# Moving transposed-stack copies to ScalarE as 32-bit words, using router indices directly, splitting one expert fewer before the routed loop, and precomputing weight addresses in the tail

A Trainium2 kernel in raw Bass, reviewed for correctness before it was run.

## The reference

~~~python
import numpy as np
import jax
import jax.numpy as jnp
def _softmax(x, axis=-1):
    return jax.nn.softmax(x, axis=axis)
def _gelu(x):
    return jax.nn.gelu(x, approximate=True)
def _silu(x):
    return jax.nn.silu(x)
def _sigmoid(x):
    return jax.nn.sigmoid(x)
def _layernorm(x, axis=-1, eps=1e-05):
    m = jnp.mean(x, axis=axis, keepdims=True)
    v = jnp.var(x, axis=axis, keepdims=True)
    return (x - m) / jnp.sqrt(v + eps)
def _scatter_add(tgt, idx, src, axis=0):
    return tgt.at[idx].add(src)
def _segment_sum(src, seg, n):
    return jax.ops.segment_sum(src, seg, n)
kernel_name = 'mk_seq_postln_d1_jaxref_r4_c0cd9e'
def setup_inputs(seed: int=0):
    np.random.seed(seed)
    _w = jnp.asarray
    def _L0_attn_setup():
        import jax, jax.numpy as jnp
        import numpy as np
        DIM = 256
        N_HEADS = 16
        HEAD_DIM = DIM // N_HEADS
        B, T = (2, 512)
        ROPE_THETA = 32.0
        EPS = 1e-06
        def precompute_freqs_1d(dim, seq_len, theta):
            freqs = theta ** (-jnp.arange(0, dim, 2, dtype=jnp.float32) / dim)
            t = jnp.arange(seq_len, dtype=jnp.float32)
            ang = t[:, None] * freqs[None, :]
            return (jnp.cos(ang), jnp.sin(ang))
        def _rms_norm(t, w):
            var = jnp.mean(t * t, axis=-1, keepdims=True)
            return t * jax.lax.rsqrt(var + EPS) * w
        def _rope(q, k, cos, sin):
            cos = cos[None, None]
            sin = sin[None, None]
            q1, q2 = jnp.split(q, 2, axis=-1)
            k1, k2 = jnp.split(k, 2, axis=-1)
            q_out = jnp.concatenate([q1 * cos - q2 * sin, q2 * cos + q1 * sin], axis=-1)
            k_out = jnp.concatenate([k1 * cos - k2 * sin, k2 * cos + k1 * sin], axis=-1)
            return (q_out, k_out)
        key = jax.random.key(seed)
        k1, k2, k3, k4, k5 = jax.random.split(key, 5)
        x = jax.random.normal(k1, (B, T, DIM), dtype=jnp.float32)
        w_qkv = jax.random.normal(k2, (3 * DIM, DIM), dtype=jnp.float32) * DIM ** (-0.5)
        w_proj = jax.random.normal(k3, (DIM, DIM), dtype=jnp.float32) * DIM ** (-0.5)
        q_norm_w = 1.0 + 0.1 * jax.random.normal(k4, (HEAD_DIM,), dtype=jnp.float32)
        k_norm_w = 1.0 + 0.1 * jax.random.normal(k5, (HEAD_DIM,), dtype=jnp.float32)
        return {'x': x, 'w_qkv': w_qkv, 'w_proj': w_proj, 'q_norm_w': q_norm_w, 'k_norm_w': k_norm_w}
    _L0_attn_in = _L0_attn_setup()
    def _L0_ffn_setup():
        import jax, jax.numpy as jnp
        import numpy as np
        D, H, O, E, TOPK = (256, 1024, 256, 8, 2)
        B, S = (4, 256)
        key = jax.random.key(seed)
        ks = jax.random.split(key, 12)
        std = 0.02
        return {'hidden_states': jax.random.normal(ks[0], (B, S, D), dtype=jnp.float32), 'norm_weight': jnp.ones((D,), dtype=jnp.float32), 'router_w': jax.random.normal(ks[1], (E, D), dtype=jnp.float32) * std, 'sw1': jax.random.normal(ks[2], (D, H), dtype=jnp.float32) * (1.0 / np.sqrt(D)), 'sb1': jnp.zeros((H,), dtype=jnp.float32), 'sw2': jax.random.normal(ks[3], (H, O), dtype=jnp.float32) * (1.0 / np.sqrt(H)), 'sb2': jnp.zeros((O,), dtype=jnp.float32), 'ew1': jax.random.normal(ks[4], (E, D, H), dtype=jnp.float32) * (1.0 / np.sqrt(D)), 'eb1': jnp.zeros((E, H), dtype=jnp.float32), 'ew2': jax.random.normal(ks[5], (E, H, O), dtype=jnp.float32) * (1.0 / np.sqrt(H)), 'eb2': jnp.zeros((E, O), dtype=jnp.float32)}
    _L0_ffn_in = _L0_ffn_setup()
    _d = {'L0_attn_x': _L0_attn_in['x'], 'L0_attn_w_qkv': _L0_attn_in['w_qkv'], 'L0_attn_w_proj': _L0_attn_in['w_proj'], 'L0_attn_q_norm_w': _L0_attn_in['q_norm_w'], 'L0_attn_k_norm_w': _L0_attn_in['k_norm_w'], 'L0_ffn_norm_weight': _L0_ffn_in['norm_weight'], 'L0_ffn_router_w': _L0_ffn_in['router_w'], 'L0_ffn_sw1': _L0_ffn_in['sw1'], 'L0_ffn_sb1': _L0_ffn_in['sb1'], 'L0_ffn_sw2': _L0_ffn_in['sw2'], 'L0_ffn_sb2': _L0_ffn_in['sb2'], 'L0_ffn_ew1': _L0_ffn_in['ew1'], 'L0_ffn_eb1': _L0_ffn_in['eb1'], 'L0_ffn_ew2': _L0_ffn_in['ew2'], 'L0_ffn_eb2': _L0_ffn_in['eb2']}
    _x0 = _d['L0_attn_x']
    _d['L0_attn_x'] = jax.random.normal(jax.random.fold_in(jax.random.key(seed), 1), (8, 512, 256), dtype=_x0.dtype)
    del _x0
    return _d
def reference(L0_attn_x, L0_attn_w_qkv, L0_attn_w_proj, L0_attn_q_norm_w, L0_attn_k_norm_w, L0_ffn_norm_weight, L0_ffn_router_w, L0_ffn_sw1, L0_ffn_sb1, L0_ffn_sw2, L0_ffn_sb2, L0_ffn_ew1, L0_ffn_eb1, L0_ffn_ew2, L0_ffn_eb2):
    def _L0_attn_ref(x, w_qkv, w_proj, q_norm_w, k_norm_w):
        import jax, jax.numpy as jnp
        import numpy as np
        DIM = 256
        N_HEADS = 16
        HEAD_DIM = DIM // N_HEADS
        B, T = (2, 512)
        ROPE_THETA = 32.0
        EPS = 1e-06
        def precompute_freqs_1d(dim, seq_len, theta):
            freqs = theta ** (-jnp.arange(0, dim, 2, dtype=jnp.float32) / dim)
            t = jnp.arange(seq_len, dtype=jnp.float32)
            ang = t[:, None] * freqs[None, :]
            return (jnp.cos(ang), jnp.sin(ang))
        def _rms_norm(t, w):
            var = jnp.mean(t * t, axis=-1, keepdims=True)
            return t * jax.lax.rsqrt(var + EPS) * w
        def _rope(q, k, cos, sin):
            cos = cos[None, None]
            sin = sin[None, None]
            q1, q2 = jnp.split(q, 2, axis=-1)
            k1, k2 = jnp.split(k, 2, axis=-1)
            q_out = jnp.concatenate([q1 * cos - q2 * sin, q2 * cos + q1 * sin], axis=-1)
            k_out = jnp.concatenate([k1 * cos - k2 * sin, k2 * cos + k1 * sin], axis=-1)
            return (q_out, k_out)
        Bc, Tc, C = x.shape
        scale = HEAD_DIM ** (-0.5)
        qkv = x @ w_qkv.T
        qkv = qkv.reshape(Bc, Tc, 3, N_HEADS, HEAD_DIM).transpose(2, 0, 3, 1, 4)
        q, k, v = (qkv[0], qkv[1], qkv[2])
        q = _rms_norm(q, q_norm_w)
        k = _rms_norm(k, k_norm_w)
        cos, sin = precompute_freqs_1d(HEAD_DIM, Tc, ROPE_THETA)
        q, k = _rope(q, k, cos, sin)
        attn = jnp.einsum('bhqd,bhkd->bhqk', q, k) * scale
        causal = jnp.triu(jnp.ones((Tc, Tc), dtype=bool), k=1)
        attn = jnp.where(causal, -jnp.inf, attn)
        attn = jax.nn.softmax(attn, axis=-1)
        out = jnp.einsum('bhqk,bhkd->bhqd', attn, v)
        out = out.transpose(0, 2, 1, 3).reshape(Bc, Tc, C)
        return out @ w_proj.T
    def _L0_ffn_ref(hidden_states, norm_weight, router_w, sw1, sb1, sw2, sb2, ew1, eb1, ew2, eb2):
        import jax, jax.numpy as jnp
        import numpy as np
        D, H, O, E, TOPK = (256, 1024, 256, 8, 2)
        B, S = (4, 256)
        b, s, d = hidden_states.shape
        var = jnp.mean(jnp.square(hidden_states), axis=-1, keepdims=True)
        normed = hidden_states * jax.lax.rsqrt(var + 1e-08) * norm_weight
        shared = jnp.maximum(normed @ sw1 + sb1, 0.0) @ sw2 + sb2
        flat = normed.reshape(-1, d)
        T = flat.shape[0]
        probs = jax.nn.sigmoid(flat @ router_w.T)
        scores, idx = jax.lax.top_k(probs, TOPK)
        w = scores / (jnp.sum(scores, axis=-1, keepdims=True) + 1e-06)
        comb = jnp.zeros((T, E), dtype=flat.dtype)
        comb = comb.at[jnp.arange(T)[:, None], idx].add(w)
        h = jnp.maximum(jnp.einsum('td,edh->teh', flat, ew1) + eb1[None, :, :], 0.0)
        eo = jnp.einsum('teh,eho->teo', h, ew2) + eb2[None, :, :]
        routed = jnp.einsum('teo,te->to', eo, comb)
        return shared + routed.reshape(b, s, -1)
    x = L0_attn_x
    x = _layernorm(x + _L0_attn_ref(x, L0_attn_w_qkv, L0_attn_w_proj, L0_attn_q_norm_w, L0_attn_k_norm_w), axis=-1)
    x = _layernorm(x + _L0_ffn_ref(x, L0_ffn_norm_weight, L0_ffn_router_w, L0_ffn_sw1, L0_ffn_sb1, L0_ffn_sw2, L0_ffn_sb2, L0_ffn_ew1, L0_ffn_eb1, L0_ffn_ew2, L0_ffn_eb2), axis=-1)
    return x
_drawn_inputs = setup_inputs
def setup_inputs(seed=0):
    import zlib
    import numpy as np
    out = dict(_drawn_inputs(seed))
    spreads = {'L0_ffn_norm_weight': (1.0, 0.2),
     'L0_ffn_sb1': (0.0, 0.1),
     'L0_ffn_sb2': (0.0, 0.1),
     'L0_ffn_eb1': (0.0, 0.1),
     'L0_ffn_eb2': (0.0, 0.1)}
    factors = {}
    for name, (base, spread) in spreads.items():
        noise = np.random.default_rng([zlib.crc32(name.encode()), seed]).standard_normal(out[name].shape)
        drawn = base * np.exp(spread * noise) if base else spread * noise
        out[name] = jnp.asarray(drawn.astype(out[name].dtype))
    for name, factor in factors.items():
        out[name] = (out[name] * factor).astype(out[name].dtype)
    return out
~~~

## The kernel before

This version passed the check below.

Parts that the change does not touch are left out, as marked.

~~~python
from contextlib import ExitStack
import numpy as np
import concourse.bass as bass
from concourse import mybir
ALU = mybir.AluOpType
ACT = mybir.ActivationFunctionType
AX = mybir.AxisListType
F32 = mybir.dt.float32
F16 = mybir.dt.float16
BF16 = mybir.dt.bfloat16
I32 = mybir.dt.int32
U32 = mybir.dt.uint32
P = 128
NB, T, D = 8, 512, 256
NH, HD = 16, 16
NT = T // P
DC = D // P
NTOK = NB * T
NTILE = NTOK // P
ROPE_THETA = 32.0
RMS_EPS = 1e-6
LN_EPS = 1e-5
FFN_EPS = 1e-8
ATT_SCALE = HD ** -0.5
WS = 16.0
RS = 64.0
SEG = (0, 640, 1024, 512)
PW = 1280
NE, H = 8, 1024
HC = H // P
SHARED = NE
TT = 256
REGION = NTOK + TT
TOPK = 2
N_SHARED = NTOK // TT
N_EARLY = 6
N_LATE = N_SHARED - N_EARLY
N_ROUTED = (TOPK * NTOK) // TT + NE - 1
N_TILES = N_ROUTED + N_LATE
R_LAST = N_ROUTED - 1
N_FULL = (TOPK * NTOK) // TT
N_SEG = 2 * NE
LOOP_END = N_FULL - 4
TB_OPS = 31
CH = H
EW = 4 * 2 * CH
SPARE = NE * REGION
N_ROWS = SPARE + (NE - 1) * TT
N_CHUNKS = 4 * (NE + 1)
ROW = 2 * D + 16
# ... lines 51 to 59 left out
NPOS = 20
QK = (-28, -24, -20, -16)
ROPE = (-27, -23, -19, -15)
ROOT = (-21, -13)
REFINE = (-20, -12)
MORE_WEIGHTS = -24
QN = (-20, -18, -12, -10)
TR = (-14, -10, -6, -2)
V = (-12, 2)
AV = (6, 11, 16, 21)
NAT = (24, 26, 28, 30)
SPLIT_A = (27, 31)
AT = (32, 36)
PROJ = (34, 38)
NORMS = (35, 39)
XN_ROWS = (38, 43)
XN_ROWS_LAST = (37, 41)
XN = (42, 48)
LG = (52,)
WEIGH = (54,)
RANK = (56,)
SCATTER = (58, 59, 61, 63)
SCATTER_2 = (64, 66, 67, 68)
STORE = (39, 43)
STORE_XT = (43, 49)
SPLIT_X = (-33,)
LOAD_XIN = (20,)
LOAD_XT = (-51,)
UNITS = tuple(range(NPOS))
CHUNK_AT = 6
CHUNK_GAP = 9
LATE_E = 3
EARLY_IN = 153
TABLE = NPOS * (NB - 1) + 57
EARLY_AT = (161, 164, 166, 168, 170, 172, 176, 178, 178, 180, 182, 185, 188, 192,
            197, 198, 199, 200, 201, 202, 203, 204, 205, 206)
G_FIRST, G_LAST = -40, 209
OPENING = {
    QK: ((-40, -39, -38, -37), (-2, -1, 3, 5)),
    ROPE: ((-40, -39, -36, -35), (-1, 0, 4, 6)),
    ROOT: ((-38, -34), (1, 7)),
# ... lines 101 to 114 left out
DISPATCHED = sorted(((c, t, k) for c in range(NB) for t in range(len(SCATTER)) for k in range(TOPK)),
# ... lines 116 to 118 left out
CHUNKS = tuple(range(4 * LATE_E)) + tuple(range(4 * NE, N_CHUNKS))
N_RAW = N_CHUNKS - len(CHUNKS)
# ... lines 121 to 130 left out
EARLY = tuple(zip(EARLY_AT, early_order()))
# ... lines 132 to 136 left out
DEEP = 6
SPREAD = ("E0", "L0 E1", "L1 E2", "L2 E3", "L3 E4", "L4 E5", "L5", "L6", "L7", "L8 L9")
assert len(SPREAD) == N_LATE
JOBS = [(int(j[1:]), None) if j[0] == "E" else (N_EARLY + int(j[1:]), N_ROUTED + int(j[1:]))
# ... lines 141 to 156 left out
BANKS = {
# ... lines 158 to 171 left out
NTH = bank_order()
def program(nc, a, S, keep):
    with ExitStack() as ctx:
        def sb(name, shape, dt):
            return ctx.enter_context(nc.sbuf_tensor(name, shape, dt))
        def ps(name, cols):
            return ctx.enter_context(nc.psum_tensor(name, [P, cols], F32))
# ... lines 179 to 228 left out
        ffn_nw = sb("ffn_nw", [P, D], F32)
        io_i = sb("io_i", [P, N_ROUTED + N_SHARED], I32)
        rcp = sb("rcp", [P, NT, NH], F32)
        st6 = sb("st6", [P, NT, 6], F32)
        mv = sb("mv", [P, NT, 2], F32)
        vv = sb("vv", [P, NT, 7], F32)
        lg = sb("lg", [P, NT, NE], F32)
        mx = sb("mx", [P, NT, 8], F32)
        ix = sb("ix", [P, NT, 8], U32)
        ixf = sb("ixf", [P, NT, 2], F32)
        oh = sb("oh", [P, NT, 2, NE], F32)
        mh = sb("mh", [P, NT, NE], F16)
        msum = keep["msum"]
        ex = sb("ex", [P, NT, 2], F32)
        pr = sb("pr", [P, NT, 2], F32)
        pr1 = sb("pr1", [P, NT, 2], F32)
        tot = sb("tot", [P, NT, 2], F32)
        sl = sb("sl", [P, NT, NE], F32)
        slm = sb("slm", [P, NT, 2, NE], F32)
# ... lines 248 to 253 left out
    with ExitStack() as ctx:
        def sb(name, shape, dt):
            return ctx.enter_context(nc.sbuf_tensor(name, shape, dt))
        def ps(name, cols):
            return ctx.enter_context(nc.psum_tensor(name, [P, cols], F32))
# ... lines 259 to 268 left out
        with ExitStack() as once:
            def scratch(name, shape, dt):
                return once.enter_context(nc.sbuf_tensor(name, shape, dt))
# ... lines 272 to 312 left out
        tr = [ps(f"tr{i}", 512) for i in range(2)]
        def qk_bank(c, t):
            if c == 0:
                return slots[t // 2][:, (t % 2) * 2 * D:(t % 2 + 1) * 2 * D]
            return (mb, pv_bank, ma, ma)[t][:, 0:2 * D] if c == 1 else ma[:, 0:2 * D]
        def halves(n):
            if n in (2, 3):
                return prob[:, 1, n - 2, 0:1024].bitcast(F16).rearrange("p (k h d) -> p k h d", k=2, h=NH)
            return nat[:, n % 2]
        def rotated(n):
            return prob[:, 1, n, 0:2 * D] if n in (2, 3) else rsum[:, n % 2, :]
        def qk_copy(n):
            return raw[:, 1, n, :] if n < NT else qk_raw[:, n % 2, :]
        def squares(n):
            return raw[:, 0, n, :] if n < NT else sq[:]
        def steps(step):
            for g in range(G_FIRST, G_LAST + 1):
                step(g)
        def routed_split(eng, step, split):
            step(0, 0, 0)
            step(0, 1, 1)
            with eng.Fori(1, N_RAW // 2) as h:
                for par in range(2):
# ... lines 336 to 353 left out
        with nc.Block() as block:
            @block.sync
            def _(sp):
# ... lines 357 to 375 left out
                for k in range(NE - 1):
                    sp.dma_start(a["xg_rows"][SPARE + k * TT:SPARE + (k + 1) * TT, :].rearrange("(j p) d -> p j d", p=P),
                                 blank[:].broadcast_to([P, 2, ROW])).then_inc(S("spare_zeroed"), 16)
                sp.wait_ge(S("w_lo"), 4)
                load_chunk(0)
# ... lines 381 to 386 left out
                def store_turned(c, u):
                    s = 2 * c + u
                    sp.wait_ge(S("mc_free"), NTH["xn", c, u] + 1)
                    sp.dma_start(a["xnT_rows"][s * P:(s + 1) * P, :],
                                 xnT[:, u].rearrange("p k j q -> p (k j q)")).then_inc(S(f"xnT_stored{u}"), 16)
                def load_shared_weights():
                    for u in range(2):
                        sp.wait_ge(S(f"chunk_stored{u}"), 16 * (len(CHUNKS) // 2))
                    sp.dma_start(wts_s[:].rearrange("p (c f) -> p c f", c=4),
                                 a["w_split"][4 * NE * P:4 * (NE + 1) * P, :].rearrange("(c p) f -> p c f", p=P)
                                 ).then_inc(S("shared_in"), 16)
                    sp.wait_ge(S("tk_done"), NT * NB)
                    sp.wait_ge(S("v_done"), 2 * NB)
                    sp.dma_start(b1[:], a["b1"]).then_inc(S("b1_in"), 16)
                    sp.dma_start(b2s[:], a["b2all"][NE, :].partition_broadcast(P)).then_inc(S("b2s_in"), 16)
                def load_expert(e):
                    if e == 0:
                        sp.wait_ge(S("pv_done"), 4 * NB)
# ... lines 405 to 408 left out
                                 a["w_split"][4 * e * P:4 * (e + 1) * P, :].rearrange("(c p) f -> p c f", p=P)
                                 ).then_inc(S("experts_in"), 16)
                def step(g):
                    for c, u in due(STORE, g):
                        store_rows(c, u)
                    for c, u in due(STORE_XT, g):
                        store_turned(c, u)
                    if g == EARLY_IN:
                        load_shared_weights()
                    if g in (163, 181, 191):
                        load_expert((163, 181, 191).index(g))
                    for k in chunk_due(g - 2):
                        sp.wait_ge(S("chunk_lo"), k + 1)
                        sp.dma_start(a["w_split"][CHUNKS[k] * P:(CHUNKS[k] + 1) * P, :], chunk_hl[:, k % 2, :]
                                     ).then_inc(S(f"chunk_stored{k % 2}"), 16)
                        if k + 2 < len(CHUNKS):
                            load_chunk(k + 2)
                    for c, _ in due(LOAD_XIN, g):
                        if c >= 1:
                            sp.wait_ge(S("y0_done"), 4 * c)
# ... lines 429 to 436 left out
                for e in range(NE):
                    row = sp.value_load(keep["ends"][0:1, e:e + 1], min_val=0, max_val=SPARE - TT)
                    sp.dma_start(a["xg_rows"][bass.ds(row, TT), :].rearrange("(j p) d -> p j d", p=P),
                                 blank[:].broadcast_to([P, 2, ROW])).then_inc(S("ends_zeroed"), 16)
                sp.wait_ge(S("ends_zeroed"), 16 * NE)
                sp.wait_ge(S("spare_zeroed"), 16 * (NE - 1))
# ... lines 443 to 506 left out
            def _(pool):
# ... lines 508 to 527 left out
                pool.iota(line_i[:], pattern=[[0, 1]], base=1, channel_multiplier=1).then_inc(S("tagged"), 1)
                pool.memset(xnh[:, :, :, 2 * D:ROW], 0.0).then_inc(S("tagged"), 1)
                for t in range(NT):
                    pool.memset(tile_f[:, t:t + 1], float(P * t)).then_inc(S("tagged"), 1)
# ... lines 532 to 535 left out
                pool.tensor_copy(xnh[:, :, :, 2 * D + 1:2 * D + 2].rearrange("p b t o -> p (b t) o"),
                                 line_i[:].unsqueeze(1).broadcast_to([P, 2 * NT, 1])).then_inc(S("tagged"), 1)
                hd2 = HD // 2
                def swap(n):
# ... lines 540 to 551 left out
                                       stab[:, t, :, hd2:HD].unsqueeze(2).broadcast_to([P, 2, NH, hd2]),
                                       ALU.mult).then_inc(S("swap_done"), 1)
                def nat_high(n):
                    pool.wait_ge(S("qn_done"), n + 1)
                    pool.wait_ge(S("tk_done"), n - 1)
                    pool.tensor_copy(nat[:, n % 2, :, :, 0:HD].rearrange("p k h d -> p (k h) d"),
                                     qn[:, n % 2, :].rearrange("p (h d) -> p h d", d=HD)).then_inc(S("nat_hi"), 1)
                def nat_twice(n):
                    pool.wait_ge(S("nat_lo"), n + 1)
                    q, k = halves(n)[:, 0], halves(n)[:, 1]
                    pool.tensor_copy(q[:, :, 2 * HD:4 * HD], q[:, :, 0:2 * HD]).then_inc(S("nat_ready"), 1)
                    pool.tensor_copy(k[:, :, 2 * HD:4 * HD].rearrange("p h (s d) -> p h s d", s=2),
                                     k[:, :, 0:2 * HD].rearrange("p h (s d) -> p h s d", s=2)[:, :, ::-1, :]
                                     ).then_inc(S("nat_ready"), 1)
                def norms(c, u):
                    k = 2 * c + u + 1
                    v = [vv[:, pair(u), i] for i in range(6)]
                    pool.wait_ge(S("var_ready"), k)
                    pool.tensor_tensor(v[1], v[0], mhalf[:], ALU.pow).then_inc(S("norm_steps"), 1)
                    pool.wait_ge(S("norm_steps"), 4 * k - 3)
                    pool.wait_ge(S("mean_neg"), k)
                    pool.tensor_tensor(vv[:, pair(u), 6], v[1], mv[:, pair(u), 0], ALU.mult).then_inc(S("shift_made"), 1)
# ... lines 574 to 578 left out
                    pool.wait_ge(S("norm_steps"), 4 * k)
                    pool.tensor_tensor(v[5], v[4], mhalf[:], ALU.pow).then_inc(S("norms_ready"), 1)
                def scatter(c, t, k):
                    if k == 0 and t == 0:
                        pool.wait_ge(S("slots_ready"), c + 1)
                        if c >= 2:
                            pool.wait_ge(S(f"scattered{c % 2}"), 16 * TOPK * NT * (c // 2))
                        pool.tensor_scalar(xnh[:, c % 2, :, 2 * D], tile_f[:], float(T * c), None, ALU.add
                                           ).then_inc(S("tagged"), 1)
                        pool.wait_ge(S("tagged"), c + NT + 5)
                    pool.indirect_dma_start(
                        a["xg_rows"], bass.IndirectOffsetOnAxis(ap=sl_i[:, c % 2, t, k:k + 1], axis=0),
                        xnh[:, c % 2, t, :], None).then_inc(S(f"scattered{c % 2}"), 16)
                def known(i):
                    h, par, slot = i // 2, i % 2, i % 4
                    if i == 0:
                        pool.wait_ge(S("tb"), TB_OPS + 1)
                    pool.wait_ge(S(f"gathered{par}"), (h + 1) * 16)
                    if i >= 4:
# ... lines 598 to 669 left out
            def _(act):
                nc.scalar.preload_act_table_set("natural_log_exp_and_others")
                w = 3 * D
                act.wait_ge(S("wqkv_in"), 16)
                act.activation(wqkv[:, 0, :, 0:2 * D], stage[:, :, 0:2 * D], ACT.Copy, scale=WS).then_inc(S("w_hi"), 1)
                act.wait_ge(S("xT_loaded"), 16)
                act.activation(xTh[:, 0, 0, :, :], xTf[:, :, :], ACT.Copy).then_inc(S("xT_hi"), 1)
                act.wait_ge(S("wproj_in"), 48)
                act.activation(wqkv[:, 0, :, 2 * D:w], stage[:, :, 2 * D:w], ACT.Copy, scale=WS).then_inc(S("w_hi"), 1)
                def split_more():
                    act.activation(wproj[:, 0, :, :], stage[:, :, w:w + D], ACT.Copy, scale=WS).then_inc(S("w_hi"), 1)
                    act.activation(wrout[:, 0, :, :], stage[:, :, w + D:], ACT.Copy, scale=RS).then_inc(S("w_hi"), 1)
                act.wait_ge(S("vst_one"), 1)
                act.wait_ge(S("eps_made"), 1)
# ... lines 684 to 700 left out
                def attended(c, g):
                    act.wait_ge(S("pv_done"), 4 * c + g + 1)
                    act.activation(raw[:, c % 2, g, :], pv_bank[:, :], ACT.Copy).then_inc(S("pv_free"), 1)
                def copied(c, t):
                    n = 4 * c + t
                    act.wait_ge(S("qk_done"), n + 1)
                    if n >= NT + 2:
                        act.wait_ge(S("rot_done"), n - 1)
                        act.wait_ge(S("swap_done"), 2 * (n - 1))
                    act.activation(qk_copy(n), qk_bank(c, t), ACT.Copy).then_inc(S("qk_copied"), 1)
                    if n >= NT + 1:
                        act.wait_ge(S("ss_done"), n)
                    act.activation(squares(n), qk_bank(c, t), ACT.Square).then_inc(S("ma_free"), 1)
                def first_high(n):
                    act.wait_ge(S("qn_done"), n + 1)
                    act.activation(halves(n)[:, :, :, 0:HD].rearrange("p k h d -> p (k h) d"),
                                   qn[:, n % 2, :].rearrange("p (h d) -> p h d", d=HD), ACT.Copy).then_inc(S("nat_hi"), 1)
                def roots(c, u):
                    k = 2 * c + u + 1
# ... lines 720 to 735 left out
                def early_hidden(m, q):
# ... lines 737 to 749 left out
                    act.wait_ge(S("relu_done"), m * HC + (q + 1) * HC // 2)
                    act.activation(hh[:, m % 2, 0, cs, :], hf[:, cs, :], ACT.Copy).then_inc(S("h_hi"), 1)
                def load_rows(h, par):
                    row = act.value_load(tab[0:1, 1, bass.ds(h * 2 + par, 1)], min_val=0, max_val=N_ROWS - TT)
# ... lines 754 to 759 left out
                def early_step(g):
                    if g == EARLY_IN:
                        act.wait_ge(S("tk_done"), NT * NB)
                        act.wait_ge(S("v_done"), 2 * NB)
                        for m in range(2):
# ... lines 765 to 781 left out
                def step(g):
                    for c, p in due(UNITS, g):
                        exps(c, p)
                    for c, i in due(AV, g - 1):
                        attended(c, i)
                    for c, t in due(QK, g):
                        copied(c, t)
                    for c, t in due(TR, g):
                        act.wait_ge(S("tq_done"), 4 * c + t + 1)
                        act.activation(stk[:, c % 2, 0, :, t * P:(t + 1) * P],
                                       ma[:, :].bitcast(F16).rearrange("p (k t) -> p k t", k=8),
                                       ACT.Copy).then_inc(S("ma_free"), 1)
                        if c == 0 and t == 0:
                            act.wait_ge(S("tk_done"), t + 1)
                            act.activation(stk[:, 0, 1, :, t * P:(t + 1) * P],
                                           mc[:, :].bitcast(F16).rearrange("p (k t) -> p k t", k=8),
                                           ACT.Copy).then_inc(S("mc_free"), 1)
                    if g == MORE_WEIGHTS:
                        split_more()
                    for c, t in due(QN, g - 1):
                        if c == 0:
                            first_high(t)
                    for c, u in due(ROOT, g):
                        roots(c, u)
                    for c, u in due(V, g):
                        act.wait_ge(S("v_done"), 2 * c + u + 1)
                        if c >= 2:
                            act.wait_ge(S("pv_done"), 4 * (c - 1))
                        act.activation(vst[:, c % 2, pair(u), :, 0:HD],
                                       ma[:, :].rearrange("p (t h d) -> p t h d", t=2, d=HD), ACT.Copy,
                                       scale=1.0 / WS).then_inc(S("ma_free"), 1)
                    for c, u in due(AT, g):
                        act.wait_ge(S("at_done"), 2 * c + u + 1)
                        act.activation(aT[:, u].rearrange("p t k q -> p (t k q)"),
                                       mb[:, :].bitcast(F16), ACT.Copy).then_inc(S("mb_free"), 1)
                    for c, u in due(XN, g):
                        act.wait_ge(S("xnT_done"), 2 * c + u + 1)
                        if c >= 1:
                            act.wait_ge(S(f"xnT_stored{u}"), 16 * c)
                        act.activation(xnT[:, u].rearrange("p k j q -> p j k q"),
                                       mc[:, :].bitcast(F16).rearrange("p (j k q) -> p j k q", j=2, k=4), ACT.Copy
                                       ).then_inc(S("mc_free"), 1)
                    for c, _ in due(LG, g - 1):
                        act.wait_ge(S("top_ready"), 4 * (c + 1))
                        act.activation(ex[:], mx[:, :, 0:2], ACT.Exp, scale=-1.0).then_inc(S("ex_ready"), 1)
                    for c, _ in due(SPLIT_X, g):
                        if c >= 1:
                            act.wait_ge(S("xT_loaded"), 16 * (c + 1))
                            if c >= 2:
                                act.wait_ge(S("v_done"), 2 * (c - 1))
                            act.activation(xTh[:, c % 2, 0, :, :], xTf[:, :, :], ACT.Copy).then_inc(S("xT_hi"), 1)
                    for k in chunk_due(g):
                        act.wait_ge(S(f"chunk_in{k % 2}"), (k // 2 + 1) * 16)
# ... lines 835 to 840 left out
                def hidden(h, par, late=False):
# ... lines 842 to 847 left out
                    for c in range(HC):
# ... lines 849 to 853 left out
                        if c % (HC // 2) == HC // 2 - 1:
                            cs = slice(c + 1 - HC // 2, c + 1)
                            act.wait_ge(S("relu_done"), m * HC + c + 1)
                            act.activation(hh[:, par, 0, cs, 0:size], hf[:, cs, 0:size], ACT.Copy).then_inc(S("h_hi"), 1)
                    if not isinstance(h, int) and late or isinstance(h, int) and N_ROUTED <= i + 2 < N_TILES:
                        row = (i + 2 + N_EARLY - N_ROUTED) * P
# ... lines 860 to 866 left out
                def split(h, par):
                    k = h * 2 + (par + 4 * LATE_E - 2)
                    wait_apart(act, S, f"chunk_in{par}", h * 16 + 16 * (len(CHUNKS) // 2))
                    wait_apart(act, S, "chunk_lo", h * 2 + (par + len(CHUNKS) - 2))
                    act.activation(split_w(k, 0), raw_w(k), ACT.Copy, scale=WS).then_inc(S("chunk_hi"), 1)
                routed_split(act, step, split)
                def finish(n):
# ... lines 874 to 889 left out
            def _(dve):
                def then(ins, name, count):
                    ins.then_inc(S(name), 1)
                    dve.wait_ge(S(name), count)
# ... lines 894 to 926 left out
                dve.wait_ge(S("const_ready"), 2)
                dve.tensor_copy(iota_e[:], iota_i[:]).then_inc(S("iota_made"), 1)
                dve.wait_ge(S("iota_made"), 1)
                dve.wait_ge(S("c_loaded"), 16)
# ... lines 931 to 975 left out
                def split_attended(c, u):
                    for t in (2 * u, 2 * u + 1):
                        dve.wait_ge(S("mb_free"), NTH["nat", c, t] + 1)
                    then(dve.tensor_copy(anh[:, pair(u), 0, :], an[:]), "an_hi", 2 * c + u + 1)
                    then(dve.tensor_tensor(anh[:, pair(u), 1, :], an[:], anh[:, pair(u), 0, :], ALU.subtract),
                         "an_ready", 2 * c + u + 1)
                def added(c, u):
# ... lines 983 to 986 left out
                    dve.scalar_tensor_tensor(y0[:, pair(u), :].rearrange("p t d -> p (t d)"), mb[:, :], 1.0 / WS,
                                             xin[:, pair(u), :].rearrange("p t d -> p (t d)"),
                                             ALU.mult, ALU.add).then_inc(S("mb_free"), 1)
                    dve.wait_ge(S("mb_free"), NTH["proj", c, u] + 1)
                    for t in (2 * u, 2 * u + 1):
                        dve.bn_stats(st6[:, t, :], y0[:, t, :]).then_inc(S("y0_done"), 1)
# ... lines 993 to 1009 left out
                    then(dve.tensor_copy(xnh[:, c % 2, pair(u), 0:D], xnf[:]), "xn_hi", k)
                    then(dve.tensor_tensor(xnh[:, c % 2, pair(u), D:2 * D], xnf[:], xnh[:, c % 2, pair(u), 0:D],
                                           ALU.subtract), "xn_lo", k)
                def chosen(c):
                    dve.wait_ge(S("lg_done"), c + 1)
                    then(dve.tensor_scalar(lg[:].rearrange("p t e -> p (t e)"), mc[:, 0:NT * NE], 1.0 / RS, None, ALU.mult),
                         "mc_free", NTH["lg", c, 0] + 1)
                    for t in range(NT):
                        dve.max(mx[:, t, :], lg[:, t, :]).then_inc(S("top_ready"), 1)
                    for t in range(NT):
                        dve.wait_ge(S("top_ready"), 4 * c + t + 1)
                        dve.max_index(ix[:, t, :], mx[:, t, :], lg[:, t, :]).then_inc(S("ix_done"), 1)
                    dve.wait_ge(S("ix_done"), 4 * c + 4)
                    then(dve.tensor_copy(ixf[:], ix[:, :, 0:2]), "ixf_done", 2 * c + 1)
                    dve.tensor_copy(xnh[:, c % 2, :, 2 * D + 2], ixf[:, :, 1]).then_inc(S("ixf_done"), 1)
                    then(dve.tensor_tensor(oh[:].rearrange("p t k e -> p (t k) e"),
                                           iota_e[:, 0, :].unsqueeze(1).broadcast_to([P, 2 * NT, NE]),
                                           ixf[:].rearrange("p t k -> p (t k)").unsqueeze(2)
                                           .broadcast_to([P, 2 * NT, NE]), ALU.is_equal), "oh_done", c + 1)
                    dve.tensor_tensor(mh[:], oh[:, :, 0, :], oh[:, :, 1, :], ALU.add).then_inc(S("mh_ready"), 1)
                def weighed(c):
                    dve.wait_ge(S("ex_ready"), c + 1)
                    then(dve.tensor_scalar(pr1[:], ex[:], 1.0, None, ALU.add), "sig_den", c + 1)
                    then(dve.reciprocal(pr[:], pr1[:]), "sig", c + 1)
                    then(dve.scalar_tensor_tensor(tot[:, :, 0:1], pr[:, :, 0:1], 1e-6, pr[:, :, 1:2],
                                                  ALU.add, ALU.add), "sig_sum", c + 1)
                    then(dve.reciprocal(tot[:, :, 1:2], tot[:, :, 0:1]), "sig_rcp", c + 1)
                    dve.tensor_tensor(keep["weights"][:, c * 2 * NT:(c + 1) * 2 * NT].rearrange("p (t k) -> p t k", k=2),
                                      pr[:], tot[:, :, 1:2].broadcast_to([P, NT, 2]), ALU.mult).then_inc(S("kept"), 1)
                def ranked(c):
                    dve.wait_ge(S("rank_done"), c + 1)
                    then(dve.tensor_tensor(sl[:], mc[:, 0:NT * NE].rearrange("p (t e) -> p t e", e=NE),
                                           iota_e[:, 1, :].unsqueeze(1).broadcast_to([P, NT, NE]), ALU.add),
                         "mc_free", NTH["rank", c, 0] + 1)
                    dve.tensor_tensor(msum[:], msum[:], mh[:], ALU.add).then_inc(S("msum_done"), 1)
                    then(dve.tensor_tensor(slm[:], oh[:], sl[:].unsqueeze(2).broadcast_to([P, NT, 2, NE]), ALU.mult),
                         "slm_done", c + 1)
                    slots_f = keep["slots"][:, c * 2 * NT:(c + 1) * 2 * NT]
                    then(dve.tensor_reduce(slots_f.rearrange("p (t k) -> p t k", k=2), slm[:], AX.X, ALU.add),
                         "slf_done", c + 1)
                    if c >= 2:
                        dve.wait_ge(S(f"scattered{c % 2}"), 16 * TOPK * NT * (c // 2))
                    dve.wait_ge(S("ixf_done"), 2 * c + 2)
                    dve.tensor_copy(sl_i[:, c % 2].rearrange("p t k -> p (t k)"), slots_f).then_inc(S("slots_ready"), 1)
                    dve.wait_ge(S("msum_done"), c + 2)
                def tables():
                    done = [0]
                    def tb(ins, last=True):
                        ins.then_inc(S("tb"), 1)
                        done[0] += 1
                        if last:
                            dve.wait_ge(S("tb"), done[0])
# ... lines 1062 to 1146 left out
                def step(g):
                    if g == TABLE:
                        tables()
                    for kind, m, q in early_due(g - 2):
                        if kind == "O" and q == 1:
                            if m == N_EARLY - 1:
                                turned(0, 0)
                                dve.wait_ge(S("counted"), 2)
                                dve.tensor_copy(e_all[:], mc[:, 0:N_ROUTED]).then_inc(S("tb"), 1)
                            early_out(m)
                            if m == N_EARLY - 1:
                                turned(0, 1)
                    if g == MORE_WEIGHTS:
                        low_more()
                    for c, t in due(TR, g):
                        if c == 0 and t == 0:
                            continue
                        if c >= 2:
                            dve.wait_ge(S("unit_ready"), 20 * (c - 1))
                        dve.wait_ge(S("tk_done"), 4 * c + t + 1)
                        dve.tensor_copy(stk[:, c % 2, 1, :, t * P:(t + 1) * P],
                                        mc[:, :].bitcast(F16).rearrange("p (k t) -> p k t", k=8)
                                        ).then_inc(S("mc_free"), 1)
                    for c, t in due(NAT, g):
                        if t > 0:
                            averaged(c, t)
                    for c, u in due(SPLIT_A, g):
                        split_attended(c, u)
                    for c, u in due(PROJ, g):
                        added(c, u)
                    for c, t in due(QN, g - 2):
                        nat_low(c, t)
# ... lines 1179 to 1304 left out
            def _(pe):
# ... lines 1306 to 1386 left out
                PIECES = ((0, 0), (0, 1), (1, 0))
# ... lines 1388 to 1438 left out
                def step(g):
# ... lines 1440 to 1467 left out
                    for c, u in due(AT, g):
                        pe.wait_ge(S("an_ready"), 2 * c + u + 1)
                        pe.wait_ge(S("mb_free"), NTH["at", c, u])
                        rows_turned(mb, anh[:].rearrange("p t h d -> p t (h d)"), u).then_inc(S("at_done"), 1)
                    for c, u in due(PROJ, g):
                        if c == 0 and u == 0:
                            pe.wait_ge(S("w_lo"), 4)
                        pe.wait_ge(S("mb_free"), max(NTH["proj", c, u], NTH["at", c, u] + 1))
                        for j in range(2):
                            for n, (x, y, k) in enumerate(pieces):
# ... lines 1478 to 1480 left out
                    for c, u in due(XN, g):
                        pe.wait_ge(S("xn_lo"), 2 * c + u + 1)
                        pe.wait_ge(S("mc_free"), NTH["xn", c, u])
                        rows_turned(mc, xnh[:, c % 2], u).then_inc(S("xnT_done"), 1)
                    for c, _ in due(LG, g):
                        pe.wait_ge(S("mc_free"), max(NTH["lg", c, 0], NTH["xn", c, 1] + 1))
                        four = [(x, y, k) for k in range(DC) for x in range(2) for y in range(2)]
                        for t in range(NT):
# ... lines 1489 to 1492 left out
                    for c, _ in due(RANK, g):
                        pe.wait_ge(S("mh_ready"), c + 1)
                        pe.wait_ge(S("msum_done"), c + 1)
                        pe.wait_ge(S("mc_free"), NTH["rank", c, 0])
                        pe.matmul(mc[:, 0:NT * NE], tri_h[:], mh[:].rearrange("p t e -> p (t e)"),
                                  start=True, stop=False, skip_group_check=True)
# ... lines 1499 to 1506 left out
                    for kind, m, q in early_due(g):
                        if kind == "H":
                            early_hidden(m, q)
                        else:
                            if m == N_EARLY - 1 and q == 1:
                                turn_rows(0, 0)
                                pe.wait_ge(S("tb"), TB_OPS)
                                pe.matmul(mc[:, 0:N_ROUTED], ones_r[:], te_h[:], start=True, stop=True).then_inc(S("counted"), 1)
                            early_output(m, q)
                            if m == N_EARLY - 1 and q == 1:
# ... lines 1517 to 1519 left out
                steps(step)
                def weights(e, chunk, w, col, n):
                    if e is None:
                        return wts_s[:, chunk * 2 * CH + w * CH + col:chunk * 2 * CH + w * CH + col + n]
# ... lines 1524 to 1526 left out
                N_IN = HC * DC * len(PIECES)
                def hidden_product(h, par, e, k):
# ... lines 1529 to 1531 left out
                    if hc % 2 == 0 and n == 0:
                        pe.wait_ge(S("relu_done"), (N_EARLY + h * 2 + par - 1) * HC + hc + 2)
                    ins = pe.matmul(hb[hc // 2][:, (hc % 2) * TT:(hc % 2) * TT + size],
                                    weights(e, c, w, hc * P, P), xgT[:, par, x * DC + c, 0:size],
# ... lines 1536 to 1557 left out
                    else:
                        e = expert_of(i)
                        pe.wait_ge(S("experts_in"), (e + 1) * 16)
                        pe.wait_ge(S("xgT_ready"), i + 1)
                    for k in range(N_IN):
                        hidden_product(h, par, e, k)
                def output(h, par, e):
                    for k in range(rows_of(h, par) // P * HC * len(PIECES)):
                        output_product(h, par, e, k)
                def both(i, e_in, e_out):
                    pe.wait_ge(S("experts_in"), (e_in + 1) * 16)
                    pe.wait_ge(S("xgT_ready"), i + 2)
                    n_out = rows_of(i // 2, i % 2) // P * HC * len(PIECES)
                    for k in range(N_IN):
                        hidden_product((i + 1) // 2, (i + 1) % 2, e_in, k)
                        for m in range(k * n_out // N_IN, (k + 1) * n_out // N_IN):
                            output_product(i // 2, i % 2, e_out, m)
                hidden(0, 0)
                def step(h, par, i):
                    if i is None or i + 2 <= R_LAST:
                        turn_rows(h + 1, par)
                    if i is None or i < N_FULL - 1:
                        hidden(h + par, 1 - par)
                        output(h, par, expert_of(h * 2 + par))
# ... lines 1582 to 1600 left out
def layer(nc, a):
    with ExitStack() as ctx:
        named = {}
        def S(name):
            if name not in named:
                named[name] = ctx.enter_context(nc.semaphore(name))
            return named[name]
        keep = {
            "slots": ctx.enter_context(nc.sbuf_tensor("keep_slots", [P, 2 * NTILE], F32)),
            "weights": ctx.enter_context(nc.sbuf_tensor("keep_weights", [P, 2 * NTILE], F32)),
            "msum": ctx.enter_context(nc.sbuf_tensor("keep_msum", [P, NT, NE], F16)),
            "tab": ctx.enter_context(nc.sbuf_tensor("keep_tab", [1, 2, N_ROUTED], I32)),
            "ends": ctx.enter_context(nc.sbuf_tensor("keep_ends", [1, NE], I32)),
            "mhalf": ctx.enter_context(nc.sbuf_tensor("keep_mhalf", [P, 2], F32)),
            "ident": ctx.enter_context(nc.sbuf_tensor("keep_ident", [P, P], F16)),
        }
        program(nc, a, S, keep)
def kernel(**inputs):
# ... lines 1619 to 1641 left out
    a = {k: nc.dram_tensor("in_" + k, x.shape, _mybir.dt.from_np(x.dtype), kind="ExternalInput").ap()
         for k, x in arrays.items()}
    for name, shape, dt in (("xnT_rows", (N_SHARED * P, 4 * TT), F16), ("resid", (NTOK, D), F32),
                            ("xg_rows", (N_ROWS, ROW), F16), ("y_tok", (1 + TOPK * NTOK + P, D), F32),
                            ("w_split", (N_CHUNKS * P, 2 * H), F16)):
        a[name] = nc.dram_tensor(name, shape, dt, kind="Internal").ap()
    a["out"] = nc.dram_tensor("out", (NTOK, D), F32, kind="ExternalOutput").ap()
# ... lines 1649 to 1652 left out
~~~

## The change

The change rebalances the engines. Pairs of fp16 values are moved as single fp32 words, which halves the element count of the transposed-stack copies on ScalarE and of the duplication copies on the Pool engine; ScalarE also takes the key-stack copy from VectorE. The fp32 copy of the expert indices is dropped: the one-hot compare reads the uint32 `ix`, and the Pool engine writes the second-choice tag itself. One expert fewer is split ahead of the routed loop, and `both` lowers its weight addresses once per hidden chunk.

~~~diff
--- before.py
+++ after.py
@@ -87,9 +87,9 @@
 LOAD_XT = (-51,)
 UNITS = tuple(range(NPOS))
 CHUNK_AT = 6
 CHUNK_GAP = 9
-LATE_E = 3
+LATE_E = 2
 EARLY_IN = 153
 TABLE = NPOS * (NB - 1) + 57
 EARLY_AT = (161, 164, 166, 168, 170, 172, 176, 178, 178, 180, 182, 185, 188, 192,
             197, 198, 199, 200, 201, 202, 203, 204, 205, 206)
@@ -234,9 +234,8 @@
         vv = sb("vv", [P, NT, 7], F32)
         lg = sb("lg", [P, NT, NE], F32)
         mx = sb("mx", [P, NT, 8], F32)
         ix = sb("ix", [P, NT, 8], U32)
-        ixf = sb("ixf", [P, NT, 2], F32)
         oh = sb("oh", [P, NT, 2, NE], F32)
         mh = sb("mh", [P, NT, NE], F16)
         msum = keep["msum"]
         ex = sb("ex", [P, NT, 2], F32)
@@ -318,12 +317,18 @@
         def halves(n):
             if n in (2, 3):
                 return prob[:, 1, n - 2, 0:1024].bitcast(F16).rearrange("p (k h d) -> p k h d", k=2, h=NH)
             return nat[:, n % 2]
+        def halves_words(n):
+            if n in (2, 3):
+                return prob[:, 1, n - 2, 0:1024].rearrange("p (k h d) -> p k h d", k=2, h=NH)
+            return nat[:].bitcast(F32)[:, n % 2]
         def rotated(n):
             return prob[:, 1, n, 0:2 * D] if n in (2, 3) else rsum[:, n % 2, :]
         def qk_copy(n):
             return raw[:, 1, n, :] if n < NT else qk_raw[:, n % 2, :]
+        def stk_words(c, t, k):
+            return stk[:].bitcast(F32)[:, c % 2, k, :, t * P // 2:(t + 1) * P // 2]
         def squares(n):
             return raw[:, 0, n, :] if n < NT else sq[:]
         def steps(step):
             for g in range(G_FIRST, G_LAST + 1):
@@ -414,10 +419,10 @@
                     for c, u in due(STORE_XT, g):
                         store_turned(c, u)
                     if g == EARLY_IN:
                         load_shared_weights()
-                    if g in (163, 181, 191):
-                        load_expert((163, 181, 191).index(g))
+                    if g in (163, 181):
+                        load_expert((163, 181).index(g))
                     for k in chunk_due(g - 2):
                         sp.wait_ge(S("chunk_lo"), k + 1)
                         sp.dma_start(a["w_split"][CHUNKS[k] * P:(CHUNKS[k] + 1) * P, :], chunk_hl[:, k % 2, :]
                                      ).then_inc(S(f"chunk_stored{k % 2}"), 16)
@@ -557,12 +562,12 @@
                     pool.tensor_copy(nat[:, n % 2, :, :, 0:HD].rearrange("p k h d -> p (k h) d"),
                                      qn[:, n % 2, :].rearrange("p (h d) -> p h d", d=HD)).then_inc(S("nat_hi"), 1)
                 def nat_twice(n):
                     pool.wait_ge(S("nat_lo"), n + 1)
-                    q, k = halves(n)[:, 0], halves(n)[:, 1]
-                    pool.tensor_copy(q[:, :, 2 * HD:4 * HD], q[:, :, 0:2 * HD]).then_inc(S("nat_ready"), 1)
-                    pool.tensor_copy(k[:, :, 2 * HD:4 * HD].rearrange("p h (s d) -> p h s d", s=2),
-                                     k[:, :, 0:2 * HD].rearrange("p h (s d) -> p h s d", s=2)[:, :, ::-1, :]
+                    q, k = halves_words(n)[:, 0], halves_words(n)[:, 1]
+                    pool.tensor_copy(q[:, :, HD:2 * HD], q[:, :, 0:HD]).then_inc(S("nat_ready"), 1)
+                    pool.tensor_copy(k[:, :, HD:2 * HD].rearrange("p h (s d) -> p h s d", s=2),
+                                     k[:, :, 0:HD].rearrange("p h (s d) -> p h s d", s=2)[:, :, ::-1, :]
                                      ).then_inc(S("nat_ready"), 1)
                 def norms(c, u):
                     k = 2 * c + u + 1
                     v = [vv[:, pair(u), i] for i in range(6)]
@@ -584,9 +589,10 @@
                         if c >= 2:
                             pool.wait_ge(S(f"scattered{c % 2}"), 16 * TOPK * NT * (c // 2))
                         pool.tensor_scalar(xnh[:, c % 2, :, 2 * D], tile_f[:], float(T * c), None, ALU.add
                                            ).then_inc(S("tagged"), 1)
-                        pool.wait_ge(S("tagged"), c + NT + 5)
+                        pool.tensor_copy(xnh[:, c % 2, :, 2 * D + 2], ix[:, :, 1]).then_inc(S("tagged"), 1)
+                        pool.wait_ge(S("tagged"), 2 * c + NT + 6)
                     pool.indirect_dma_start(
                         a["xg_rows"], bass.IndirectOffsetOnAxis(ap=sl_i[:, c % 2, t, k:k + 1], axis=0),
                         xnh[:, c % 2, t, :], None).then_inc(S(f"scattered{c % 2}"), 16)
                 def known(i):
@@ -787,16 +793,13 @@
                     for c, t in due(QK, g):
                         copied(c, t)
                     for c, t in due(TR, g):
                         act.wait_ge(S("tq_done"), 4 * c + t + 1)
-                        act.activation(stk[:, c % 2, 0, :, t * P:(t + 1) * P],
-                                       ma[:, :].bitcast(F16).rearrange("p (k t) -> p k t", k=8),
+                        act.activation(stk_words(c, t, 0), ma[:, :].rearrange("p (k t) -> p k t", k=8),
                                        ACT.Copy).then_inc(S("ma_free"), 1)
-                        if c == 0 and t == 0:
-                            act.wait_ge(S("tk_done"), t + 1)
-                            act.activation(stk[:, 0, 1, :, t * P:(t + 1) * P],
-                                           mc[:, :].bitcast(F16).rearrange("p (k t) -> p k t", k=8),
-                                           ACT.Copy).then_inc(S("mc_free"), 1)
+                        act.wait_ge(S("tk_done"), 4 * c + t + 1)
+                        act.activation(stk_words(c, t, 1), mc[:, :].rearrange("p (k t) -> p k t", k=8),
+                                       ACT.Copy).then_inc(S("mc_free"), 1)
                     if g == MORE_WEIGHTS:
                         split_more()
                     for c, t in due(QN, g - 1):
                         if c == 0:
@@ -811,16 +814,16 @@
                                        ma[:, :].rearrange("p (t h d) -> p t h d", t=2, d=HD), ACT.Copy,
                                        scale=1.0 / WS).then_inc(S("ma_free"), 1)
                     for c, u in due(AT, g):
                         act.wait_ge(S("at_done"), 2 * c + u + 1)
-                        act.activation(aT[:, u].rearrange("p t k q -> p (t k q)"),
-                                       mb[:, :].bitcast(F16), ACT.Copy).then_inc(S("mb_free"), 1)
+                        act.activation(aT[:, u].rearrange("p t k q -> p (t k q)").bitcast(F32),
+                                       mb[:, :], ACT.Copy).then_inc(S("mb_free"), 1)
                     for c, u in due(XN, g):
                         act.wait_ge(S("xnT_done"), 2 * c + u + 1)
                         if c >= 1:
                             act.wait_ge(S(f"xnT_stored{u}"), 16 * c)
-                        act.activation(xnT[:, u].rearrange("p k j q -> p j k q"),
-                                       mc[:, :].bitcast(F16).rearrange("p (j k q) -> p j k q", j=2, k=4), ACT.Copy
+                        act.activation(xnT[:].bitcast(F32)[:, u].rearrange("p k j q -> p j k q"),
+                                       mc[:, :].rearrange("p (j k q) -> p j k q", j=2, k=4), ACT.Copy
                                        ).then_inc(S("mc_free"), 1)
                     for c, _ in due(LG, g - 1):
                         act.wait_ge(S("top_ready"), 4 * (c + 1))
                         act.activation(ex[:], mx[:, :, 0:2], ACT.Exp, scale=-1.0).then_inc(S("ex_ready"), 1)
@@ -1015,18 +1018,17 @@
                     then(dve.tensor_scalar(lg[:].rearrange("p t e -> p (t e)"), mc[:, 0:NT * NE], 1.0 / RS, None, ALU.mult),
                          "mc_free", NTH["lg", c, 0] + 1)
                     for t in range(NT):
                         dve.max(mx[:, t, :], lg[:, t, :]).then_inc(S("top_ready"), 1)
+                    if c >= 1:
+                        dve.wait_ge(S("tagged"), 2 * c + NT + 4)
                     for t in range(NT):
                         dve.wait_ge(S("top_ready"), 4 * c + t + 1)
                         dve.max_index(ix[:, t, :], mx[:, t, :], lg[:, t, :]).then_inc(S("ix_done"), 1)
                     dve.wait_ge(S("ix_done"), 4 * c + 4)
-                    then(dve.tensor_copy(ixf[:], ix[:, :, 0:2]), "ixf_done", 2 * c + 1)
-                    dve.tensor_copy(xnh[:, c % 2, :, 2 * D + 2], ixf[:, :, 1]).then_inc(S("ixf_done"), 1)
-                    then(dve.tensor_tensor(oh[:].rearrange("p t k e -> p (t k) e"),
-                                           iota_e[:, 0, :].unsqueeze(1).broadcast_to([P, 2 * NT, NE]),
-                                           ixf[:].rearrange("p t k -> p (t k)").unsqueeze(2)
-                                           .broadcast_to([P, 2 * NT, NE]), ALU.is_equal), "oh_done", c + 1)
+                    then(dve.tensor_tensor(oh[:], iota_e[:, 0, :].unsqueeze(1).unsqueeze(1).broadcast_to([P, NT, 2, NE]),
+                                           ix[:, :, 0:2].unsqueeze(3).broadcast_to([P, NT, 2, NE]), ALU.is_equal),
+                         "oh_done", c + 1)
                     dve.tensor_tensor(mh[:], oh[:, :, 0, :], oh[:, :, 1, :], ALU.add).then_inc(S("mh_ready"), 1)
                 def weighed(c):
                     dve.wait_ge(S("ex_ready"), c + 1)
                     then(dve.tensor_scalar(pr1[:], ex[:], 1.0, None, ALU.add), "sig_den", c + 1)
@@ -1048,9 +1050,8 @@
                     then(dve.tensor_reduce(slots_f.rearrange("p (t k) -> p t k", k=2), slm[:], AX.X, ALU.add),
                          "slf_done", c + 1)
                     if c >= 2:
                         dve.wait_ge(S(f"scattered{c % 2}"), 16 * TOPK * NT * (c // 2))
-                    dve.wait_ge(S("ixf_done"), 2 * c + 2)
                     dve.tensor_copy(sl_i[:, c % 2].rearrange("p t k -> p (t k)"), slots_f).then_inc(S("slots_ready"), 1)
                     dve.wait_ge(S("msum_done"), c + 2)
                 def tables():
                     done = [0]
@@ -1157,17 +1158,8 @@
                             if m == N_EARLY - 1:
                                 turned(0, 1)
                     if g == MORE_WEIGHTS:
                         low_more()
-                    for c, t in due(TR, g):
-                        if c == 0 and t == 0:
-                            continue
-                        if c >= 2:
-                            dve.wait_ge(S("unit_ready"), 20 * (c - 1))
-                        dve.wait_ge(S("tk_done"), 4 * c + t + 1)
-                        dve.tensor_copy(stk[:, c % 2, 1, :, t * P:(t + 1) * P],
-                                        mc[:, :].bitcast(F16).rearrange("p (k t) -> p k t", k=8)
-                                        ).then_inc(S("mc_free"), 1)
                     for c, t in due(NAT, g):
                         if t > 0:
                             averaged(c, t)
                     for c, u in due(SPLIT_A, g):
@@ -1563,13 +1555,21 @@
                         hidden_product(h, par, e, k)
                 def output(h, par, e):
                     for k in range(rows_of(h, par) // P * HC * len(PIECES)):
                         output_product(h, par, e, k)
+                def addresses(e_in, e_out, hc, n_out):
+                    for c in range(DC):
+                        for w in range(2):
+                            pe.lower_ap(weights(e_in, c, w, hc * P, P), for_matmul_weights=True)
+                    for w in range(2):
+                        pe.lower_ap(weights(e_out, DC + hc * D // CH, w, hc * D % CH, D))
                 def both(i, e_in, e_out):
                     pe.wait_ge(S("experts_in"), (e_in + 1) * 16)
                     pe.wait_ge(S("xgT_ready"), i + 2)
                     n_out = rows_of(i // 2, i % 2) // P * HC * len(PIECES)
                     for k in range(N_IN):
+                        if k % (DC * len(PIECES)) == 0:
+                            addresses(e_in, e_out, k // (DC * len(PIECES)), n_out)
                         hidden_product((i + 1) // 2, (i + 1) % 2, e_in, k)
                         for m in range(k * n_out // N_IN, (k + 1) * n_out // N_IN):
                             output_product(i // 2, i % 2, e_out, m)
                 hidden(0, 0)
~~~

## The check

The check is the build for the chip, then a run in the instruction-level simulator with its race detector on. The run must end, and the outputs must be finite and agree with the reference within bounds. The ways it can end:

A. it passes
B. a data race: two accesses to the same memory (SBUF, PSUM or DRAM) that nothing orders, a PSUM bank conflict among them
C. a semaphore race: a wait that different increments can meet, or an increment or clear that is not ordered with a wait and can change what the wait sees
D. deadlock or hang: instructions wait on each other for ever, whether the build finds the cycle, the simulator stops, or the run times out
E. NaN or inf turns up in an output or on the way
F. wrong values: finite, but they differ from the reference by more than the check allows
G. a read of memory that was never written or still holds another tile's data, or an access out of bounds
H. the build refuses the kernel: no space, an operand or instruction that the hardware rules do not allow, or a check of the builder such as low-precision accumulation
I. the chip stops the program with an error

## The review, before the run

**Expert split (`LATE_E` 3 to 2).** `CHUNKS` falls from 16 to 12 entries and `N_RAW` rises from 20 to 24.
- Both counts are even, so chunk parity and the `16 * (len(CHUNKS) // 2)` waits still hold, at six per parity.
- The last early chunk moves from g=141 to g=105 (`CHUNK_AT`, `CHUNK_GAP`), before `EARLY_IN` = 153.
- `load_expert` now runs twice, which matches.
- In the loop, `k = h * 2 + (par + 4 * LATE_E - 2)` gives k=8 at h=1, par=0 and k=31 at h=12. Tile step 25 stays below `LOOP_END` = 28.

Liveness has less margin. Expert e is fully split at step 4e-3 (formerly 4e-7). PE wants it one tile ahead, at step 4e-1 when each earlier expert fills four tiles. A hang needs a shortfall of about two tiles over the earlier experts. Counts should average 1024 with a spread of perhaps 60, so such a shortfall is unlikely.

Expert 2's SBUF slot is now written by the loop split instead of `load_expert(2)`. The expert slots appear to reuse attention-phase memory. Whether any wait in the unseen part of `load_expert` protected that slot cannot be read here. This place deserves the least trust.

**Key stack on ScalarE.** VectorE's wait `unit_ready >= 20 * (c - 1)` is gone.
- ScalarE reaches TR(c,0) at g=20c-14 after `exps(c-1, 6)`, so it has already followed PE past all units of c-2. The existing k=0 copy relied on the same order.
- Order on `mc` modulo 20 is xn 2, tk 6, xn 8, tk 10, lg 12, tk 14, rank 16, tk 18.
- ScalarE itself frees the bank before tk0 and tk1. Before tk2 it has passed `top_ready`, which follows the lg release. Before tk3, rank is released by VectorE work that should need only earlier ScalarE steps. No cycle found.
- `mc_free` increments stay serialised by PE's waits on the bank.
- VectorE loses its `tk_done` wait, but `nat_low` should still be ordered through `nat_hi`, since `nat_high` waits `tk_done >= n - 1`.

**Word views.** `stk_words` takes 64 words per 128 fp16, matching 8x64 from the bank. `aT` is 512 words. `xnT` is j=2, k=4, q=64. `halves_words` halves each extent, and the reversed blocks become 8 words. `halves` needs d=64 from 1024 elements, so `prob` is four bytes wide. A finite fp16 in the upper half cannot set all eight fp32 exponent bits, so no NaN or inf arises. A zero or tiny upper half makes an fp32 subnormal; a flush there would cost a low-order neighbour, which is rare.

**Indices and tags.** The old wait `c + NT + 5` implies NT+4 setup increments. With two per chunk, the total after chunk c is 2c+NT+6, exactly the new Pool wait. VectorE's `2 * c + NT + 4` before `max_index` means both Pool instructions of c-1 are done, so `ix` is not overwritten early. Pool reads `ix` after `slots_ready >= c + 1`, which follows `ix_done`. Its writes to `xnh` follow the `scattered` wait, and the DMA follows `tagged`.

The one-hot compare uses three free dimensions, as the `slm` product already does. The Trainium skill's VectorE page says integer operands are converted to fp32, exact below 2^24; values are 0 to 7. Pool already casts `line_i` into the fp16 `xnh`, so the uint32 cast is routine. Pool is a new reader of `ix` at the end; a later buffer laid over `ix` would need to follow that read. The final scatters provide that order for anything waiting on them.

**Address lowering.** `addresses` uses the same `weights(e, c, w, hc * P, P)` slices as `hidden_product`; `k // 6` is hc for `N_IN` = 48. The second-layer slices cover chunks 2 and 3 correctly. It adds no data access. The risk is only register pressure or an unsupported call at build.

Chances: A 0.61, B 0.13, C 0.03, D 0.07, E 0.01, F 0.05, G 0.02, H 0.07, I 0.01.

Forecast: A

## The result

The version passed the check. It also gave the right result on a Trainium2 chip.

## Which parts matter

Each of these was run through the same check:

- the change without its part at lines 561 to 798 (from `q, k = halves(n)[:, 0], halves(n)[:, 1]`) of the kernel before: deadlocked ("DeadlockException: Deadlock detected! / simulate(): machine quiescent with 36 timeline(s) still parked — deadlock: /   core 0 I-2200: parked on SemWait { wait: SyncWait { sync_type: semaphore, id: 202, ant_name: Some("tq_done"), wait_mode: sem_ge_imm, wait_value: Some(4), wait_reg: None }, receive_overhead_ns: 8 }")
- the change without its part at lines 1161 to 1572 (from `for c, t in due(TR, g):`) of the kernel before: failed with a data race ("PsumBankConflict: PSUM bank conflict (core 0): DVE READ(mc) and the earlier PE WRITE(mc) both use PSUM bank 7, partitions 0-31, and nothing orders them: the earlier instruction is PE instruction #79 and engine DVE is only synchronized with PE instructions through #68. Two engines may not access one 2048-byte PSUM bank within the same 32-partition quadrant at the same time, reads included and whether or not their bytes overlap (here partitions 0-127 on PE and 0-127 on DVE): the bank is one single-ported RAM per partition and the hardware does not arbitrat")

## Why

The two runs with a part left out decide the centre of the change: the key-stack copy out of `mc` moves from VectorE to ScalarE, and its two halves must move together.

**One reader, one release.** After the change, ScalarE waits `act.wait_ge(S("tk_done"), 4 * c + t + 1)`, copies through `stk_words(c, t, 1)` and adds one to `mc_free`. The VectorE loop that did this for all but c=0, t=0 is deleted. Each key-stack use of the bank still gives exactly one release, so the unchanged `NTH` counts still fit.

- Without the VectorE deletion, both engines copy and both add to `mc_free`. ScalarE's release can admit the next PE write before VectorE has read. The tool reports this: `DVE READ(mc)` against an earlier `PE WRITE(mc)`, with VectorE synchronised only through an earlier PE instruction.
- Without the ScalarE addition, only c=0, t=0 is copied. The first release of `mc` that goes missing is the one after the (0,1) key transposes; PE's wait lines are not shown. ScalarE later reaches `act.wait_ge(S("tq_done"), 4 * c + t + 1)`; value 4 means c=0, t=3. The reading that fits is that PE waits for a release nobody gives, and ScalarE waits for PE's fourth query transposes.
- That run also drops the second `tagged` increment. VectorE's wait at c=1 is 2+4+4 = 10, and only 8+1 = 9 would arrive. This would have been a second hang; the report does not single it out.

**Reuse of `stk`.** VectorE's wait on `unit_ready` is gone. For c >= 2 ScalarE reaches TR(c,0) at g=20c-14, after `exps(c-1, 6)`, so all units of c-2 are behind it. The query copy had no wait on `unit_ready` before the change either. The body of `exps` is not shown; the race detector found nothing.

**Tags and `ix`.** The old Pool wait implies NT+4 setup increments. With two per chunk, the total after chunk c is 2c+NT+6, which is `pool.wait_ge(S("tagged"), 2 * c + NT + 6)`. Had the old `c + NT + 5` stayed, chunk 0 could have scattered after the first increment alone, and from c=1 the wait would already be met (not run). VectorE's `2 * c + NT + 4` holds the next `max_index` until Pool has read `ix`. Pool's read follows `slots_ready`, which VectorE raises after `ix_done`.

**Word copies.** Extents halve consistently: 8x64 words for `stk`, 512 for `aT`, 2x4x64 for `xnT`. A finite fp16 in the upper half cannot set all eight fp32 exponent bits, so no NaN or infinity can form. An upper half below 2^-17 in magnitude makes the word an fp32 subnormal or zero. The Trainium skill's page on ScalarE activation tables reports bitwise agreement on subnormals for the functions tested, but does not say that Copy was among them.

**Fewer early experts.** `CHUNKS` becomes 12 and `N_RAW` 24, both even, so the per-parity counts stand, and two `load_expert` calls match `LATE_E = 2`.

**Not settled.** No run isolates the `LATE_E` change, the word views of `aT` and `xnT`, the uint32 compare or `addresses`. The last was left out together with the VectorE deletion, and that run failed on the bank. Whether a much more skewed routing would starve PE of a split expert is not run.

## On a chip

This version also gave the right result on a Trainium2 chip, so correctness on the tried input does not rest on the simulator alone. Open is what the engine does with a word whose upper fp16 is tiny: a right result does not tell whether such words are kept. Open too are routing counts that shorten the time to split an expert; nothing shown tests them.

## The review in hindsight

The forecast was right. The deciding step was following `mc` through its uses and finding that "`mc_free` increments stay serialised by PE's waits on the bank", with ScalarE the only remaining reader of the key transposes. The two partial runs show that this handover is a sensitive place: one half alone races, the other half alone hangs. The count of `tagged`, 2c+NT+6 against two increments per chunk, was also worked out correctly.

The least trust was put in expert 2's slot. The full check found no race there, but no run isolates it, and the handover of `mc` is the place where the runs show a failure.

One step is too light: a tiny upper half was called "rare". In the low-order half of `xnh`, a value between 1 and 2 leaves a remainder of up to 2^-11, and about one in 64 of these lies below 2^-17, more for smaller values. A flush would therefore touch a noticeable share of low-order neighbours. What protects the result is that they are small, or that no flush happens; the shown runs do not tell which.

## What to carry to other kernels

When a PSUM evacuation moves from one engine to another, check that every use of the bank keeps the number of releases its waits were counted for, and that no release comes before the last read: an extra release can let PE write a bank still being read, and a missing one can park PE. The runs here ended in a bank conflict and a deadlock. When an instruction with an increment is added, recompute every wait on that semaphore from the setup count up. When fp16 pairs are copied as fp32 words, check what bit patterns the upper half can make, subnormals included.
